# First two edge chunks gathered from raw node features and normalised in place, with the matrix-multiply gather starting at chunk 2

A Trainium2 kernel in Tile, reviewed for correctness before it was run.

## The reference

~~~python
import numpy as np
import jax
import jax.numpy as jnp
def _softmax(x, axis=-1):
    return jax.nn.softmax(x, axis=axis)
def _gelu(x):
    return jax.nn.gelu(x, approximate=True)
def _silu(x):
    return jax.nn.silu(x)
def _sigmoid(x):
    return jax.nn.sigmoid(x)
def _layernorm(x, axis=-1, eps=1e-05):
    m = jnp.mean(x, axis=axis, keepdims=True)
    v = jnp.var(x, axis=axis, keepdims=True)
    return (x - m) / jnp.sqrt(v + eps)
def _scatter_add(tgt, idx, src, axis=0):
    return tgt.at[idx].add(src)
def _segment_sum(src, seg, n):
    return jax.ops.segment_sum(src, seg, n)
kernel_name = 'mk_gnn_preln_d1_gnn_r8_3a1a56'
def setup_inputs(seed: int=0):
    np.random.seed(seed)
    _w = jnp.asarray
    def _rec_inputs():
        import jax
        import jax.numpy as jnp
        _gk = jax.random.key(seed)
        x = -0.0009044 + 1 * jax.random.normal(jax.random.fold_in(_gk, 1), (12500, 32), jnp.float32)
        src = jax.random.randint(jax.random.fold_in(_gk, 2), (400000,), 0, 12500, jnp.int32)
        dst = jax.random.randint(jax.random.fold_in(_gk, 3), (400000,), 0, 12500, jnp.int32)
        _o = jnp.argsort(dst, stable=True)
        src = src[_o]
        dst = dst[_o]
        edge_attr_32 = 0.000196303 + 1.00016 * jax.random.normal(jax.random.fold_in(_gk, 11), (400000, 32), jnp.float32)
        return (x, src, dst, edge_attr_32)
    x, src, dst, edge_attr_32 = _rec_inputs()
    def _L0_gnn_setup():
        import jax, jax.numpy as jnp
        import numpy as np
        N_NODES = 6250
        N_EDGES = 100000
        X_DIM = 32
        E_DIM = 32
        HID = 64
        OUT = 32
        key = jax.random.key(seed)
        ks = jax.random.split(key, 6)
        x = jax.random.normal(ks[0], (N_NODES, X_DIM), dtype=jnp.float32)
        edge_index = jax.random.randint(ks[1], (2, N_EDGES), 0, N_NODES, dtype=jnp.int64)
        edge_attr = jax.random.normal(ks[2], (N_EDGES, E_DIM), dtype=jnp.float32)
        in_dim = 2 * X_DIM + E_DIM
        W1 = jax.random.normal(ks[3], (in_dim, HID), dtype=jnp.float32) * (1.0 / np.sqrt(in_dim))
        b1 = jnp.zeros((HID,), dtype=jnp.float32)
        W2 = jax.random.normal(ks[4], (HID, OUT), dtype=jnp.float32) * (1.0 / np.sqrt(HID))
        b2 = jnp.zeros((OUT,), dtype=jnp.float32)
        return {'x': x, 'edge_index': edge_index, 'edge_attr': edge_attr, 'W1': W1, 'b1': b1, 'W2': W2, 'b2': b2}
    _L0_gnn_all = _L0_gnn_setup()
    _L0_gnn_in = {k: v for k, v in _L0_gnn_all.items() if k in ('W1', 'b1', 'W2', 'b2')}
    del _L0_gnn_all
    return {'x': x, 'src': src, 'dst': dst, 'edge_attr_32': edge_attr_32, 'L0_gnn_W1': _L0_gnn_in['W1'], 'L0_gnn_b1': _L0_gnn_in['b1'], 'L0_gnn_W2': _L0_gnn_in['W2'], 'L0_gnn_b2': _L0_gnn_in['b2']}
def reference(x, src, dst, edge_attr_32, L0_gnn_W1, L0_gnn_b1, L0_gnn_W2, L0_gnn_b2):
    import jax
    import jax.numpy as jnp
    def _L0_gnn_ref(x, edge_index, edge_attr, W1, b1, W2, b2):
        import jax, jax.numpy as jnp
        import numpy as np
        N_NODES = 6250
        N_EDGES = 100000
        X_DIM = 32
        E_DIM = 32
        HID = 64
        OUT = 32
        num_nodes = x.shape[0]
        rol, col = (edge_index[0], edge_index[1])
        e_feat = jnp.concatenate([x[rol], x[col], edge_attr], axis=-1)
        h = jax.nn.relu(e_feat @ W1 + b1)
        v = h @ W2 + b2
        x_cand = jax.ops.segment_max(v, col, num_segments=num_nodes)
        return jnp.maximum(x_cand, x[:, -v.shape[-1]:])
    edge_index = jnp.stack([src, dst])
    h = jnp.maximum(_layernorm(x, axis=-1), 0.0)
    x = x + _L0_gnn_ref(h, edge_index, edge_attr_32, L0_gnn_W1, L0_gnn_b1, L0_gnn_W2, L0_gnn_b2)
    return x
_drawn_inputs = setup_inputs
def setup_inputs(seed=0):
    import zlib
    import numpy as np
    out = dict(_drawn_inputs(seed))
    spreads = {'L0_gnn_b1': (0.0, 0.1), 'L0_gnn_b2': (0.0, 0.1)}
    factors = {}
    for name, (base, spread) in spreads.items():
        noise = np.random.default_rng([zlib.crc32(name.encode()), seed]).standard_normal(out[name].shape)
        drawn = base * np.exp(spread * noise) if base else spread * noise
        out[name] = jnp.asarray(drawn.astype(out[name].dtype))
    for name, factor in factors.items():
        out[name] = (out[name] * factor).astype(out[name].dtype)
    return out
~~~

## The kernel before

This version passed the check below.

~~~python
from contextlib import ExitStack
import concourse.bass as bass
import concourse.tile as tile
from concourse import mybir
from concourse.masks import make_identity
from concourse._compat import with_exitstack
F32 = mybir.dt.float32
F32R = mybir.dt.float32r
F16 = mybir.dt.float16
BF16 = mybir.dt.bfloat16
I32 = mybir.dt.int32
AF = mybir.ActivationFunctionType
ALU = mybir.AluOpType
AX = mybir.AxisListType
DRAM = bass.MemoryType.DRAM
PSUM = bass.MemoryType.PSUM
SP = mybir.EngineType.SP
PE = mybir.EngineType.PE
DVE = mybir.EngineType.DVE
ACT = mybir.EngineType.Activation
P = 128
N = 12500
E = 400000
D = 32
HID = 64
NT = 98
NP = P * NT
NS = 4
W = 32
C = 512
J = C // P
K = C // D
NCH = 196
S = NCH * C
SE = E // NS
TS = S // P
EP = NS * S
KEYS = 4
LOAD = 4
A1 = 7
A0 = NT // A1
MM = 4
MMC = range(NCH - 1)
SOME = 3
AHEAD = 4
BLOCK = 14
NB = NCH // BLOCK
FIRST = 16
PIECE = 2 * A0
GP = 3
ROUND = 12582912.0
LOW = 1e30
BY_ACT = range(A1 - 2, A1)
ZERO = 392
WEIGHTS = 6 * HID + D + P + 1
EPS = 1e-5
def ap(t, offset, dims):
    return bass.AP(tensor=t.tensor, offset=t.offset + offset, ap=dims)
@with_exitstack
def gnn_kernel(ctx, tc, x, src, src_mm, src_t, dst, dst_ext, lo, lo_c, ends_b, edge_attr, weights, w1, w2, b2, out):
    nc = tc.nc
    const = ctx.enter_context(tc.tile_pool(name="const", bufs=1))
    dram = ctx.enter_context(tc.tile_pool(name="dram", bufs=1, space=DRAM))
    gathered = ctx.enter_context(tc.tile_pool(name="gathered", bufs=24))
    h_d = dram.tile([NP, D], F32, name="h_d")
    q_d = dram.tile([NP, HID], F32, name="q_d")
    pen_d = dram.tile([EP], BF16, name="pen_d")
    top_d = [dram.tile([NP, D], F32, name=f"top_d{k}") for k in range(2)]
    key_d = dram.tile([len(MMC) * MM * P], F16, name="key_d")
    acc_d = dram.tile([NP, D], F32, name="acc_d")
    v_d = dram.tile([P, D], F32, name="v_d")
    xs = const.tile([P, NT, D], F32, name="xs")
    x_v = x.rearrange("(p t) f -> p t f", p=P)
    h_v = h_d.rearrange("(p t) f -> p t f", p=P)
    pieces = [slice(k, min(k + PIECE, NT)) for k in range(0, NT, PIECE)]
    nc.scalar.dma_start(xs[:, pieces[GP]], x_v[:, pieces[GP]])
    for k in range(GP):
        (nc.sync, nc.scalar)[k % 2].dma_start(xs[:, pieces[k]], x_v[:, pieces[k]])
    src_i = const.tile([P, NCH, K], I32, name="src_i")
    nc.sync.dma_start(src_i.rearrange("p c t -> p (c t)"), src)
    lo_i = const.tile([1, NCH, NS], I32, name="lo_i")
    nc.sync.dma_start(lo_i, lo_c.rearrange("(o c) s -> o c s", o=1))
    ident = const.tile([P, P], F32, name="ident")
    make_identity(nc, ident)
    counts = const.tile([P, W + A1 + A0], F32, name="counts")
    nc.gpsimd.iota(counts[:, :W], pattern=[[1, W]], base=1, channel_multiplier=0,
                   allow_small_or_imprecise_dtypes=True)
    nc.gpsimd.iota(counts[:, W:W + A1], pattern=[[1, A1]], base=0, channel_multiplier=A1,
                   allow_small_or_imprecise_dtypes=True)
    nc.gpsimd.iota(counts[:, W + A1:], pattern=[[1, A0]], base=0, channel_multiplier=0,
                   allow_small_or_imprecise_dtypes=True)
    below = const.tile([P, NCH], F32, name="below")
    for s in range(NS):
        nc.gpsimd.iota(below[s * W:(s + 1) * W], pattern=[[0, NCH]], base=0, channel_multiplier=-1,
                       allow_small_or_imprecise_dtypes=True)
    key_n = const.tile([P, A1], F32, name="key_n")
    nc.gpsimd.iota(key_n, pattern=[[-1, A1]], base=0, channel_multiplier=-A1,
                   allow_small_or_imprecise_dtypes=True)
    hs = const.tile([P, 2, A1, D, A0], F32R, name="hs")
    place_k = const.tile([P, len(MMC) * MM], F32, name="place_k")
    wt = const.tile([P, WEIGHTS], F32, name="wt")
    nc.scalar.dma_start(wt, weights)
    wq = wt[:, 0:4 * HID]
    w1a = wt[:, 4 * HID:5 * HID]
    w1c = wt[:, 5 * HID:6 * HID]
    w2x = wt[:, 6 * HID:6 * HID + D]
    b2r = wt[:, 6 * HID + D:6 * HID + D + P]
    b1c = wt[:, 6 * HID + D + P:WEIGHTS]
    ones = const.tile([P, 1], F32, name="ones")
    nc.gpsimd.memset(ones, 1.0)
    bad = const.tile([P, NB + 1, 2], F32, name="bad")
    nc.gpsimd.memset(bad[:, NB], 0.0)
    general_i = const.tile([1, 1], I32, name="general_i")
    def gather(c):
        n = min(K - MM * (c in MMC), (SE - c * C) // D)
        parts = []
        for k in range(0, n, SOME):
            parts.append(gathered.tile([P, SOME, D], F32, name="gh"))
            for i in range(min(SOME, n - k)):
                nc.gpsimd.indirect_dma_start(
                    out=parts[-1][:, i, :], out_offset=None, in_=h_d[:, :],
                    in_offset=bass.IndirectOffsetOnAxis(ap=src_i[:, c, k + i:k + i + 1], axis=0))
        return parts
    early = ctx.enter_context(tc.tile_pool(name="early", bufs=2))
    early_ps = ctx.enter_context(tc.tile_pool(name="early_ps", bufs=1, space=PSUM))
    ctx.enter_context(tc.manual_schedule(engines={SP, PE, DVE, ACT}))
    consts = early_ps.tile([P, C], F32, name="consts")[:, :W + A1 + A0]
    count_ps, key_ps, place_ps = consts[:, :W], consts[:, W:W + A1], consts[:, W + A1:]
    nc.vector.tensor_copy(consts, counts)
    keys = {}
    hots = {}
    masks = {}
    mm_rows = {}
    gh = {}
    hts = {}
    loaded_b, ats = {}, {}
    def group(out, of, last=None):
        nc.vector.tensor_scalar(out, of, 1.0 / A0, 0.5 / A0 - 0.5, op0=ALU.mult, op1=ALU.add)
        nc.vector.tensor_scalar(out, out, ROUND, None, op0=ALU.add)
        nc.vector.tensor_scalar(out if last is None else last, out, ROUND, None, op0=ALU.subtract)
    def places(start, stop):
        se = src_i[:, MMC.start + start:MMC.start + stop, K - MM:]
        pk = place_k.rearrange("p (c m) -> p c m", m=MM)[:, start:stop]
        group(pk, se)
        nc.vector.scalar_tensor_tensor(pk, pk, -float(A0), se, op0=ALU.mult, op1=ALU.add)
    def load_keys(c, queue=nc.scalar):
        if c in MMC and c % KEYS == 0:
            n = min(KEYS, MMC.stop - c)
            kb = early.tile([P, KEYS, MM * P], F16, name="kb", bufs=2)
            queue.dma_start(kb[:, :n], ap(key_d, (c - MMC.start) * MM * P,
                                           [[0, P], [MM * P, n], [1, MM * P]]))
            for k in range(n):
                keys[c + k] = kb[:, k]
    def hot_of(c):
        if c not in hots:
            hots[c] = early.tile([P, A1, MM * P], F32R, name="hot", bufs=2)
        return hots[c]
    def one_hots(c, start, stop):
        if c not in MMC:
            return
        n = stop - start
        nc.vector.tensor_tensor(hot_of(c)[:, start:stop], keys[c][:, None, :].to_broadcast([P, n, MM * P]),
                                key_ps[:, start:stop, None].to_broadcast([P, n, MM * P]), op=ALU.is_equal)
    def one_hots_act(c, groups=BY_ACT):
        if c not in MMC:
            return
        for k in groups:
            away = early.tile([P, MM * P], F32, name="away", bufs=2)
            nc.scalar.activation(away, keys[c], AF.Square, bias=key_n[:, k:k + 1])
            nc.scalar.activation(hot_of(c)[:, k], away, AF.Relu, bias=ones, scale=-1.0)
    def mask_of(c):
        if c in MMC:
            masks[c] = early.tile([P, MM, A0], F32, name="mask", bufs=2)
            nc.vector.tensor_tensor(
                masks[c], place_ps[:, None, :].to_broadcast([P, MM, A0]),
                place_k[:, (c - MMC.start) * MM:(c - MMC.start + 1) * MM, None].to_broadcast([P, MM, A0]),
                op=ALU.is_equal)
    def tile(c, m):
        if c not in MMC:
            return
        if m == 0:
            mm_rows[c] = early.tile([P, MM, D], F32, name="gm", bufs=6)
        hot = hots[c]
        e = slice(m * P, (m + 1) * P)
        po = early_ps.tile([P, C], F32, name="pv", bufs=3)[:, :D * A0]
        for k in range(A1):
            for part in range(2):
                nc.tensor.matmul(po, hot[:, k, e], hs[:, part, k].rearrange("p f a -> p (f a)"),
                                 start=(k == 0 and part == 0), stop=(k == A1 - 1 and part == 1))
        of_group = po.rearrange("p (f a) -> p f a", a=A0)
        one = early.tile([P, D, A0], F32, name="one", bufs=2)
        nc.vector.tensor_tensor(one, of_group, masks[c][:, m, None, :].to_broadcast([P, D, A0]), op=ALU.mult)
        nc.vector.tensor_reduce(mm_rows[c][:, m, :], one, axis=AX.X, op=ALU.max)
    def to_features(c, part):
        if c >= NCH:
            return
        if c not in hts:
            hts[c] = early.tile([P, K, D], F32, name="ht", bufs=4)
        ht = hts[c]
        n = min(K - MM * (c in MMC), (SE - c * C) // D)
        if part < J:
            r = slice(part * SOME, min((part + 1) * SOME, n))
            if r.start < n:
                nc.vector.transpose(ht[:, r].rearrange("p k e -> p (k e)"),
                                    gh[c][part][:, :r.stop - r.start].rearrange("p k f -> p (k f)"))
        elif c in MMC:
            nc.vector.transpose(ht[:, n:].rearrange("p k e -> p (k e)"),
                                mm_rows.pop(c).rearrange("p k f -> p (k f)"))
        elif n < K:
            nc.vector.memset(ht[:, n:], 0.0)
    def load_block(b, queue=nc.scalar):
        edges = early.tile([P, 2, NS * BLOCK, J], I32, name="di")
        queue.dma_start(edges, dst[:, b])
        ends = early.tile([P, 2, NS * BLOCK], I32, name="ends")
        queue.dma_start(ends, ap(ends_b, b * 2 * NS * BLOCK, [[0, P], [NS * BLOCK, 2], [1, NS * BLOCK]]))
        loaded_b[b] = edges[:, 0], edges[:, 1], ends[:, 0], ends[:, 1]
    def make_block(b):
        di, dn, lo_b, hi_b = loaded_b.pop(b)
        at = ats[b] = early.tile([P, NS * BLOCK, J], F32, name="at")
        step = early.tile([P, NS * BLOCK, J], F32, name="step", bufs=1)
        wide = early.tile([P, NS * BLOCK], F32, name="wide", bufs=1)
        nc.vector.tensor_tensor(at, di, lo_b[:, :, None].to_broadcast([P, NS * BLOCK, J]), op=ALU.subtract)
        nc.vector.tensor_tensor(step, di, dn, op=ALU.is_gt)
        nc.vector.tensor_reduce(bad[:, b, 0:1], step, axis=AX.XY, op=ALU.max)
        nc.vector.tensor_tensor(step, di, dn, op=ALU.not_equal)
        nc.vector.scalar_tensor_tensor(at, at, 1.0, step, op0=ALU.add, op1=ALU.mult)
        nc.vector.tensor_tensor(wide, hi_b, lo_b, op=ALU.subtract)
        nc.vector.tensor_reduce(bad[:, b, 1:2], wide, axis=AX.X, op=ALU.max)
    again = src_i.rearrange("p c t -> p (c t)").bitcast(F32).rearrange("p (t f) -> p t f", f=D)
    with tc.tile_pool(name="nodes", bufs=1) as pool, tc.tile_pool(name="nodes_ps", bufs=2, space=PSUM) as ps:
        sp = pool.tile([P, len(MMC) * MM], I32, name="sp")
        nc.scalar.dma_start(sp, src_mm)
        load_block(0, nc.sync)
        zero = early.tile([P, ZERO], F32, name="zero", bufs=1)
        nc.gpsimd.memset(zero, 0.0)
        h = pool.tile([P, NT, D], F32, name="h")
        sq = pool.tile([P, NT, D], F32, name="sq")
        eps = pool.tile([P, 1], F32, name="eps")
        nc.gpsimd.memset(eps, EPS)
        half = pool.tile([P, pieces[GP].stop - pieces[GP].start, D // 2], F32, name="half")
        lo_w = pool.tile([P, NCH], I32, name="lo_w")
        nc.scalar.dma_start(lo_w, ap(lo, 0, [[NCH, NS], [0, W], [1, NCH]]))
        shares = [(nc.gpsimd if k == GP else nc.vector, pool.tile([P, 2, PIECE], F32, name=f"st{k}"), r)
                  for k, r in enumerate(pieces)]
        def total(v, out, of):
            if v is nc.vector:
                v.tensor_reduce(out, of, axis=AX.X, op=ALU.add)
                return
            k = D // 2
            v.tensor_tensor(half, of[:, :, :k], of[:, :, k:], op=ALU.add)
            while k > 2:
                k //= 2
                v.tensor_tensor(half[:, :, :k], half[:, :, :k], half[:, :, k:2 * k], op=ALU.add)
            v.tensor_tensor(out[:, :, None], half[:, :, 0:1], half[:, :, 1:2], op=ALU.add)
        for k in (0, 1, GP, 2):
            v, st, r = shares[k]
            n = r.stop - r.start
            total(v, st[:, 0, :n], xs[:, r])
            mean = st[:, 0, :n, None].to_broadcast([P, n, D])
            if v is nc.vector:
                v.scalar_tensor_tensor(h[:, r], mean, -1.0 / D, xs[:, r], op0=ALU.mult, op1=ALU.add)
            else:
                v.tensor_scalar(st[:, 0, :n], st[:, 0, :n], 1.0 / D, None, op0=ALU.mult)
                v.tensor_tensor(h[:, r], xs[:, r], mean, op=ALU.subtract)
            nc.scalar.activation(sq[:, r], h[:, r], AF.Square)
        for v, st, r in shares:
            n = r.stop - r.start
            total(v, st[:, 1, :n], sq[:, r])
            nc.scalar.activation(st[:, 0, :n], st[:, 1, :n], AF.Sqrt, scale=1.0 / D, bias=eps)
        for v, st, r in shares:
            n = r.stop - r.start
            nc.vector.reciprocal(st[:, 1, :n], st[:, 0, :n])
            factor = st[:, 1, :n, None].to_broadcast([P, n, D])
            nc.vector.scalar_tensor_tensor(h[:, r], h[:, r], 0.0, factor, op0=ALU.max, op1=ALU.mult)
            nc.sync.dma_start(h_v[:, r], h[:, r])
        for c in range(2):
            gh[c] = gather(c)
        q_v = q_d.rearrange("(p t) o -> p t o", p=P)
        steps = [[(k, min(4, NT - k)) for k in range(t, min(t + 16, NT), 4)] for t in range(0, NT, 16)]
        hts_q = []
        def q_transpose(i):
            fours = steps[i]
            rows = fours[0][1] * D
            hp = ps.tile([P, 4, P], F32, name="hp")
            for j, (k, n) in enumerate(fours):
                nc.tensor.transpose(hp[:n * D, j], h[:, k:k + n].rearrange("p t f -> p (t f)"), ident)
            hts_q.append(pool.tile([P, 4, P], F32, name="hq", bufs=2))
            nc.vector.tensor_copy(hts_q[i][:rows, :len(fours)], hp[:rows, :len(fours)])
        def q_multiply(i):
            fours = steps[i]
            qs = pool.tile([P, 16, HID], F32, name="qs", bufs=4)
            for j in range(0, len(fours), 2):
                two = fours[j:j + 2]
                pp = ps.tile([P, 8, HID], F32, name="pp", bufs=2)
                for m, (k, n) in enumerate(two):
                    nc.tensor.matmul(pp[:, 4 * m:4 * m + n].rearrange("p t o -> p (t o)"), hts_q[i][:n * D, j + m],
                                     wq[:n * D, :n * HID], start=True, stop=True)
                k, n = two[0][0] - fours[0][0], sum(n for _, n in two)
                nc.scalar.activation(qs[:, k:k + n], pp[:, :n], AF.Copy)
            k, n = fours[0][0], sum(n for _, n in fours)
            nc.sync.dma_start(q_v[:, k:k + n], qs[:, :n])
        def parts_of(k):
            r = pieces[k]
            g = slice(r.start // A0, r.stop // A0)
            return [h[:, r].rearrange("p (g a) f -> p g a f", a=A0)] + \
                [hs[:, part, g].rearrange("p g f a -> p g a f") for part in range(2)]
        def split_1(k):
            hr, h1, _ = parts_of(k)
            nc.scalar.activation(h1, hr, AF.Copy)
        def split_2(k):
            hr, h1, h2 = parts_of(k)
            nc.vector.tensor_tensor(h2, hr, h1, op=ALU.subtract)
        for k in range(2):
            split_1(k)
            q_transpose(k)
        key = pool.tile([P, len(MMC) * MM], F32, name="key")
        key16 = pool.tile([P, len(MMC) * MM], F16, name="key16")
        group(key, sp, key16)
        nc.sync.dma_start(key_d.rearrange("(p e) -> p e", p=P), key16)
        load_keys(0, nc.sync)
        de = pool.tile([P, EP // P + 1], I32, name="de")
        nc.sync.dma_start(de, ap(dst_ext, 0, [[EP // P, P], [1, EP // P + 1]]))
        for i in range(len(steps)):
            q_multiply(i)
            if i + 2 < len(steps):
                q_transpose(i + 2)
            if i < len(pieces):
                split_2(i)
                if i + 2 < len(pieces):
                    split_1(i + 2)
        one_hots(0, 0, BY_ACT.start)
        one_hots_act(0)
        places(0, FIRST)
        mask_of(0)
        nc.vector.tensor_tensor(below, below, lo_w, op=ALU.subtract)
        pen = pool.tile([P, EP // P], BF16, name="pen")
        for k in range(0, EP // P, EP // P // 4):
            r = slice(k, k + EP // P // 4)
            nc.vector.tensor_tensor(pen[:, r], de[:, k + 1:k + 1 + EP // P // 4], de[:, r], op=ALU.not_equal)
            nc.scalar.activation(pen[:, r], pen[:, r], AF.Copy, scale=-LOW)
        nc.sync.dma_start(pen_d.rearrange("(p e) -> p e", p=P), pen)
        tile(0, 0)
        to_features(0, 0)
        one_hots_act(1, range(3, A1))
        one_hots(1, 0, 3)
        mask_of(1)
        for m in range(1, MM):
            tile(0, m)
            to_features(0, m)
        to_features(0, J)
    ea_v = edge_attr.rearrange("s f e -> (s f) e")
    with tc.tile_pool(name="edges", bufs=3) as pool, tc.tile_pool(name="edges_ps", bufs=1, space=PSUM) as ps:
        loaded = {}
        windows = {}
        ofs = {}
        bases = {}
        def load(c, queue=nc.scalar):
            if c % LOAD == 0:
                n = min(LOAD, NCH - c) * C
                ea = pool.tile([P, LOAD * C], F32, name="ea", bufs=2)
                nc.sync.dma_start(ea[:, :n], ea_v[:, c * C:c * C + n])
                db = pool.tile([P, LOAD * C], I32, name="db", bufs=2)
                pb = pool.tile([P, LOAD * C], BF16, name="pb", bufs=2)
                queue.dma_start(db[:, :n], ap(dst_ext, 1 + c * C, [[S, NS], [0, D], [1, n]]))
                queue.dma_start(pb[:, :n], ap(pen_d, c * C, [[S, NS], [0, D], [1, n]]))
                for k in range(c, min(c + LOAD, NCH)):
                    loaded[k] = [t[:, (k - c) * C:(k - c + 1) * C] for t in (ea, db, pb)]
            if c % 2 == 0:
                _, base = nc.values_load_multi_w_load_instructions(
                    lo_i[0:1, c:c + 2], engines=[SP], min_val=0, max_val=N,
                    skip_runtime_bounds_check_because="dst is a node, or N where the host pads")
                for k in range(2):
                    bases[c + k] = base[k * NS:(k + 1) * NS]
            qw = pool.tile([P, HID], F32, name="qw", bufs=8)
            for s in range(NS):
                nc.sync.dma_start(qw[s * W:(s + 1) * W, :], q_d[bass.ds(bases[c][s], W), :])
            windows[c] = qw, bases.pop(c)
        def window_hots(c):
            of = ofs[c] = pool.tile([P, C], F32, name="of", bufs=3)
            nc.scalar.activation(of, loaded[c][1], AF.Square, bias=below[:, c:c + 1])
            nc.scalar.activation(of, of, AF.Relu, bias=ones, scale=-1.0)
        def lasts(c):
            last = pool.tile([P, J, NS, W], F32, name="last", bufs=2)
            at = ats[c // BLOCK].rearrange("p (s c) j -> p s c j", s=NS)[:, :, c % BLOCK].rearrange("p s j -> p j s")
            nc.vector.tensor_tensor(last, count_ps[:, None, None, :].to_broadcast([P, J, NS, W]),
                                    at[:, :, :, None].to_broadcast([P, J, NS, W]), op=ALU.is_equal)
            return last
        def leave_1(c, sm):
            px = early_ps.tile([P, C], F32, name="pv", bufs=3).rearrange("p (j q) -> p j q", j=J)
            for j in range(J):
                nc.tensor.transpose(px[:, j, :], sm[:, j * P:(j + 1) * P], ident)
            so = pool.tile([P, J, P], F32, name="so", bufs=2)
            nc.vector.tensor_tensor(so, px, b2r[:, None, :].to_broadcast([P, J, P]), op=ALU.add)
            return so
        def leave_2(c, so, last):
            pw = early_ps.tile([P, C], F32, name="pv", bufs=3)[:, :2 * D]
            for j in range(J):
                for g in range(2):
                    nc.tensor.matmul(pw[g * 2 * W:(g + 1) * 2 * W],
                                     last[:, j, 2 * g:2 * g + 2].rearrange("p s w -> p (s w)"),
                                     so[:, j, g * 2 * D:(g + 1) * 2 * D], start=(j == 0), stop=(j == J - 1))
            wo = pool.tile([P, 2 * D], F32, name="wo")
            nc.scalar.activation(wo, pw, AF.Copy)
            _, base = windows.pop(c)
            for s in range(NS):
                g = slice(s * W, (s + 1) * W)
                nc.sync.dma_start(top_d[s % 2][bass.ds(base[s], W), :], wo[g, s % 2 * D:(s % 2 + 1) * D])
        def into_ph(ph, pairs, start, stop):
            for s in range(NS):
                g = slice(s * D, (s + 1) * D)
                for x, (w, e) in enumerate(pairs):
                    nc.tensor.matmul(ph[s][x * HID:(x + 1) * HID], w[g], e[g], start=start, stop=stop)
        def edges_into(c):
            if c < NCH:
                ph = [ps.tile([P, C], F32, name=f"ph{s}") for s in range(NS)]
                into_ph(ph, [(w1c, loaded[c + x][0]) for x in range(2)], True, False)
                return ph
        def windows_into(c, ph):
            if c < NCH:
                into_ph(ph, [(windows[c + x][0], ofs.pop(c + x)) for x in range(2)], False, False)
        for c in range(AHEAD):
            load(c, nc.sync)
        make_block(0)
        for c in range(2):
            window_hots(c)
        one_hots_act(2)
        for m in range(MM):
            tile(1, m)
            to_features(1, m)
            if m < 2:
                one_hots(2, *((0, 2), (2, BY_ACT.start))[m])
        to_features(1, J)
        for t in top_d:
            nc.scalar.dma_start(ap(t, 0, [[NT * D, P], [ZERO, NT * D // ZERO], [1, ZERO]]),
                                zero[:, None, :].to_broadcast([P, NT * D // ZERO, ZERO]))
        mask_of(2)
        ph = edges_into(0)
        windows_into(0, ph)
        sm = None
        leave = lambda: None
        for c in range(0, NCH, 2):
            a, b = c + 2, c + 3
            for k in range(a, min(a + 2, NCH)):
                gh[k] = gather(k)
            load_keys(a + 2)
            for k in range(c + AHEAD, min(c + AHEAD + 2, NCH)):
                load(k)
            b_next = (c + 3 * AHEAD) // BLOCK
            if c % LOAD and b_next < NB and b_next not in ats and b_next not in loaded_b:
                load_block(b_next)
            if a == NCH - 2:
                nc.gpsimd.tensor_tensor(again.rearrange("p (g a) f -> p g a f", a=A0),
                                        hs[:, 0].rearrange("p g f a -> p g a f"),
                                        hs[:, 1].rearrange("p g f a -> p g a f"), op=ALU.add)
            tile(a, 0)
            to_features(a, 0)
            ht = [hts.pop(c + x).rearrange("p k e -> p (k e)") for x in range(2)]
            into_ph(ph, [(w1a, ht[x]) for x in range(2)], False, True)
            hid = []
            for s in range(NS):
                hid.append(pool.tile([P, C], F32, name="hid", bufs=6))
                nc.scalar.activation(hid[s], ph[s], AF.Relu, bias=b1c)
            for k in range(a, min(a + 2, NCH)):
                window_hots(k)
            one_hots_act(b)
            one_hots(b, 0, 2)
            tile(a, 1)
            to_features(a, 1)
            one_hots(b, 2, BY_ACT.start)
            mask_of(b)
            tile(a, 2)
            to_features(a, 2)
            last = [lasts(c)]
            ph = edges_into(a)
            pv = [early_ps.tile([P, C], F32, name="pv", bufs=3) for x in range(2)]
            for s in range(NS):
                for x in range(2):
                    g = slice(x * HID, (x + 1) * HID)
                    nc.tensor.matmul(pv[x][s * D:(s + 1) * D], w2x[g], hid[s][g], start=True, stop=True)
            windows_into(a, ph)
            leave()
            sms = []
            for x in range(2):
                before = -LOW if sm is None else sm[:, C - 1:C]
                sm = pool.tile([P, C], F32, name="sm", bufs=3)
                nc.vector.tensor_tensor_scan(sm, loaded.pop(c + x)[2], pv[x], before, op0=ALU.add, op1=ALU.max)
                sms.append(sm)
            tile(a, 3)
            one_hots_act(a + 2)
            to_features(a, 3)
            to_features(a, J)
            so = leave_1(c, sms[0])
            last.append(lasts(c + 1))
            tile(b, 0)
            to_features(b, 0)
            one_hots(a + 2, 0, 2)
            leave_2(c, so, last[0])
            tile(b, 1)
            to_features(b, 1)
            so = leave_1(c + 1, sms[1])
            one_hots(a + 2, 2, BY_ACT.start)
            mask_of(a + 2)
            tile(b, 2)
            to_features(b, 2)
            if c == 2 * AHEAD:
                places(FIRST, len(MMC))
            if (c + 4) % BLOCK == 0 and (c + 4) // BLOCK < NB:
                make_block((c + 4) // BLOCK)
            tile(b, 3)
            to_features(b, 3)
            to_features(b, J)
            if c == (NB - 1) * BLOCK:
                nc.vector.tensor_scalar(bad[:, :NB, 1], bad[:, :NB, 1], float(W), None, op0=ALU.is_ge)
                nc.vector.tensor_tensor(bad[0:1, NB], lo_i[:, NCH - 1, :2], lo_i[:, 0, 2:], op=ALU.subtract)
                nc.vector.tensor_scalar(bad[0:1, NB], bad[0:1, NB], float(-W), None, op0=ALU.is_gt)
                worst = pool.tile([P, 1], F32, name="worst", bufs=1)
                nc.vector.tensor_reduce(worst, bad, axis=AX.XY, op=ALU.max)
                bp = early_ps.tile([P, C], F32, name="pv", bufs=3)[0:1, 0:1]
                nc.tensor.matmul(bp, worst, ones, start=True, stop=True)
                nc.vector.tensor_copy(general_i, bp)
            leave = lambda c=c + 1, so=so, last=last[1]: leave_2(c, so, last)
        leave()
    with tc.tile_pool(name="out", bufs=1) as pool:
        acc = pool.tile([P, NT, D], F32, name="acc")
        part = pool.tile([P, NT, D], F32, name="part")
        top_v = [t.rearrange("(p t) f -> p t f", p=P) for t in top_d]
        flag = nc.values_load(general_i[0:1, 0:1], min_val=0, max_val=P)
        with tc.If(flag > 0):
            with tc.tile_pool(name="general", bufs=1) as gp, tc.tile_pool(name="general_ps", bufs=1, space=PSUM) as ps:
                acc_v = acc_d.rearrange("(p t) f -> p (t f)", p=P)
                nc.vector.memset(acc, 0.0)
                nc.sync.dma_start(acc_v, acc.rearrange("p t f -> p (t f)"))
                lower = gp.tile([P, P], F32, name="lower")
                nc.gpsimd.iota(lower, pattern=[[-1, P]], base=0, channel_multiplier=1,
                               allow_small_or_imprecise_dtypes=True)
                nc.vector.tensor_scalar(lower, lower, 0.0, None, op0=ALU.is_gt)
                w1f = gp.tile([3 * D, HID], F32, name="w1f")
                nc.sync.dma_start(w1f, w1)
                w2f = gp.tile([HID + 1, D], F32, name="w2f")
                nc.sync.dma_start(w2f[:HID], w2)
                nc.sync.dma_start(w2f[HID:], b2[None, :])
                hid = gp.tile([HID + 1, P], F32, name="hid1")
                nc.vector.memset(hid[HID:], 1.0)
                dst_t = dst_ext[1:1 + EP].rearrange("(s t p) -> s t p", s=NS, p=P)
                ea_t = edge_attr.rearrange("s f (t p) -> s t f p", p=P)
                with tc.For_i(0, TS, 1) as i:
                    for s in range(NS):
                        d_ap = dst_t[s, bass.ds(i, 1), :]
                        dc = gp.tile([P, 1], I32, name="dc")
                        dr = gp.tile([P, P], I32, name="dr")
                        sc = gp.tile([P, 1], I32, name="sc")
                        nc.sync.dma_start(dc, d_ap.rearrange("o p -> p o"))
                        nc.sync.dma_start(dr, d_ap.to_broadcast([P, P]))
                        nc.sync.dma_start(sc, src_t[s, bass.ds(i, 1), :].rearrange("o p -> p o"))
                        xg = gp.tile([P, 2 * D], F32, name="xg")
                        for k, idx in ((0, sc), (1, dc)):
                            nc.gpsimd.indirect_dma_start(
                                out=xg[:, k * D:(k + 1) * D], out_offset=None, in_=h_d[:, :],
                                in_offset=bass.IndirectOffsetOnAxis(ap=idx[:, :1], axis=0))
                        xt = gp.tile([3 * D, P], F32, name="xt")
                        nc.sync.dma_start(xt[2 * D:], ea_t[s, bass.ds(i, 1)].rearrange("o f p -> (o f) p"))
                        pg = ps.tile([2 * D, P], F32, name="pg")
                        nc.tensor.transpose(pg, xg, ident)
                        nc.vector.tensor_copy(xt[:2 * D], pg)
                        p1 = ps.tile([HID, P], F32, name="p1")
                        nc.tensor.matmul(p1, w1f, xt, start=True, stop=True)
                        nc.scalar.activation(hid[:HID], p1, AF.Relu, bias=b1c[:HID])
                        p2 = ps.tile([P, D], F32, name="p2")
                        nc.tensor.matmul(p2, hid, w2f, start=True, stop=True)
                        ve = gp.tile([P, D], F32, name="ve")
                        nc.vector.tensor_copy(ve, p2)
                        nc.sync.dma_start(v_d, ve)
                        sb = gp.tile([P, P, D], F32, name="sb")
                        nc.sync.dma_start(sb, v_d[None, :, :].to_broadcast([P, P, D]))
                        dcf = gp.tile([P, 1], F32, name="dcf")
                        nc.vector.tensor_copy(dcf, dc)
                        eq = gp.tile([P, P], F32, name="eq")
                        nc.vector.tensor_scalar(eq, dr, dcf, None, op0=ALU.is_equal)
                        nc.vector.tensor_tensor(sb, sb, eq[:, :, None].to_broadcast([P, P, D]), op=ALU.mult)
                        top = gp.tile([P, D], F32, name="top")
                        nc.vector.tensor_reduce(top, sb.rearrange("p j f -> p f j"), axis=AX.X, op=ALU.max)
                        nc.vector.tensor_tensor(eq, eq, lower, op=ALU.mult)
                        rep = gp.tile([P, 1], F32, name="rep")
                        nc.vector.tensor_reduce(rep, eq, axis=AX.X, op=ALU.max)
                        nc.vector.scalar_tensor_tensor(rep, rep, float(NP), dcf, op0=ALU.mult, op1=ALU.add)
                        to = gp.tile([P, 1], I32, name="to")
                        nc.vector.tensor_copy(to, rep)
                        old = gp.tile([P, D], F32, name="old")
                        nc.gpsimd.indirect_dma_start(
                            out=old, out_offset=None, in_=acc_d[:, :],
                            in_offset=bass.IndirectOffsetOnAxis(ap=dc[:, :1], axis=0))
                        nc.vector.tensor_tensor(top, top, old, op=ALU.max)
                        nc.gpsimd.indirect_dma_start(
                            out=acc_d[:, :], out_offset=bass.IndirectOffsetOnAxis(ap=to[:, :1], axis=0),
                            in_=top, in_offset=None, bounds_check=NP - 1, oob_is_err=False)
                nc.sync.dma_start(acc.rearrange("p t f -> p (t f)"), acc_v)
                nc.vector.memset(part, 0.0)
                for t, of in zip(top_v, (acc, part)):
                    nc.sync.dma_start(t, of)
        for r in pieces:
            nc.sync.dma_start(acc[:, r], top_v[0][:, r])
            nc.scalar.dma_start(part[:, r], top_v[1][:, r])
        out_v = out.rearrange("(p t) f -> p t f", p=P)
        for r in pieces:
            nc.vector.tensor_tensor(acc[:, r], acc[:, r], part[:, r], op=ALU.max)
            nc.vector.tensor_tensor(acc[:, r], acc[:, r], again[:, r], op=ALU.max)
            nc.vector.tensor_tensor(acc[:, r], acc[:, r], xs[:, r], op=ALU.add)
            nc.sync.dma_start(out_v[:, r], acc[:, r])
def kernel(x, src, dst, edge_attr_32, L0_gnn_W1, L0_gnn_b1, L0_gnn_W2, L0_gnn_b2):
    import numpy as np
    import concourse.bacc as bacc
    from concourse.bass_utils import run_bass_kernel_spmd
    x, src, dst, ea = (np.asarray(a) for a in (x, src, dst, edge_attr_32))
    xp = np.zeros((NP, D), x.dtype)
    xp[:N] = x
    def stripes(a, fill):
        out = np.full((NS, S) + a.shape[1:], fill, a.dtype)
        out[:, :SE] = a.reshape((NS, SE) + a.shape[1:])
        return out
    sp = stripes(src, 0)
    dp = stripes(dst, N)
    dn = np.full((NS, S), N, dst.dtype)
    dn[:, :SE - 1] = dp[:, 1:SE]
    dn[:, SE - 1] = NP
    ep = stripes(ea, 0)
    sc = np.ascontiguousarray(sp.reshape(NS, NCH, K, D).transpose(1, 2, 0, 3).reshape(NCH, K, P))
    sm = sc[MMC.start:MMC.stop, K - MM:]
    w1, w2 = np.asarray(L0_gnn_W1), np.asarray(L0_gnn_W2)
    wt = np.zeros((P, WEIGHTS), w1.dtype)
    for a in range(4):
        g = slice(a * D, (a + 1) * D)
        wt[g, a * HID:(a + 1) * HID] = w1[D:2 * D]
        wt[g, 4 * HID:5 * HID] = w1[:D]
        wt[g, 5 * HID:6 * HID] = w1[2 * D:]
        wt[:, 6 * HID + (1 + a) * D:6 * HID + (2 + a) * D] = np.asarray(L0_gnn_b2)
    for a in range(2):
        g = slice(a * HID, (a + 1) * HID)
        wt[g, 6 * HID:6 * HID + D] = w2
        wt[g, WEIGHTS - 1] = np.asarray(L0_gnn_b1)
    arrays = {
        "x": xp,
        "src": np.ascontiguousarray(sc.transpose(2, 0, 1).reshape(P, NCH * K)),
        "src_mm": np.ascontiguousarray(sm.reshape(P, len(MMC) * MM)),
        "src_t": sp.reshape(NS, TS, P),
        "dst": np.ascontiguousarray(np.stack([a.reshape(NS, NB, BLOCK, J, P) for a in (dp, dn)])
                                    .transpose(5, 2, 0, 1, 3, 4).reshape(P, NB, 2, NS * BLOCK, J)),
        "dst_ext": np.concatenate([np.full(1, N, dst.dtype), dp.reshape(-1)]),
        "lo": np.ascontiguousarray(dp[:, ::C]),
        "lo_c": np.ascontiguousarray(dp[:, ::C].T),
        "ends": np.ascontiguousarray(np.stack([dp[:, ::C], dp[:, np.minimum(np.arange(C, S + 1, C), SE) - 1]])
                                     .reshape(2, NS, NB, BLOCK).transpose(2, 0, 1, 3)),
        "edge_attr": np.ascontiguousarray(ep.transpose(0, 2, 1)),
        "weights": wt,
        "w1": np.ascontiguousarray(L0_gnn_W1),
        "w2": np.ascontiguousarray(L0_gnn_W2),
        "b2": np.ascontiguousarray(L0_gnn_b2),
    }
    nc = bacc.Bacc("TRN2", target_bir_lowering=False, num_devices=1)
    args = [
        nc.dram_tensor(f"in_{name}", a.shape, mybir.dt.from_np(a.dtype), kind="ExternalInput").ap()
        for name, a in arrays.items()
    ]
    args.append(nc.dram_tensor("out_0", (NP, D), F32, kind="ExternalOutput").ap())
    with tile.TileContext(nc) as tc:
        gnn_kernel(tc, *args)
    r = run_bass_kernel_spmd(nc, [{f"in_{name}": a for name, a in arrays.items()}], core_ids=[0])
    return r.results[0]["out_0"][:N]
~~~

## The change

The gathers for chunks 0 and 1 no longer wait for the normalised table `h_d`. They fetch rows of `x` as soon as a small first piece of `src_i` has landed, and layer norm and ReLU are applied to the gathered rows. These steps are interleaved with the `q_d` computation, and the one-hot gather now covers chunks 2 to 194. The Pool share of the node norm is dropped so that Pool can issue gathers from the start, and the gather ring shrinks to make room for the new tiles.

~~~diff
--- before.py
+++ after.py
@@ -29,8 +29,9 @@
 W = 32
 C = 512
 J = C // P
 K = C // D
+HALF = K // 2
 NCH = 196
 S = NCH * C
 SE = E // NS
 TS = S // P
@@ -39,9 +40,9 @@
 LOAD = 4
 A1 = 7
 A0 = NT // A1
 MM = 4
-MMC = range(NCH - 1)
+MMC = range(2, NCH - 1)
 SOME = 3
 AHEAD = 4
 BLOCK = 14
 NB = NCH // BLOCK
@@ -60,25 +61,26 @@
 def gnn_kernel(ctx, tc, x, src, src_mm, src_t, dst, dst_ext, lo, lo_c, ends_b, edge_attr, weights, w1, w2, b2, out):
     nc = tc.nc
     const = ctx.enter_context(tc.tile_pool(name="const", bufs=1))
     dram = ctx.enter_context(tc.tile_pool(name="dram", bufs=1, space=DRAM))
-    gathered = ctx.enter_context(tc.tile_pool(name="gathered", bufs=24))
+    gathered = ctx.enter_context(tc.tile_pool(name="gathered", bufs=20))
     h_d = dram.tile([NP, D], F32, name="h_d")
     q_d = dram.tile([NP, HID], F32, name="q_d")
     pen_d = dram.tile([EP], BF16, name="pen_d")
     top_d = [dram.tile([NP, D], F32, name=f"top_d{k}") for k in range(2)]
     key_d = dram.tile([len(MMC) * MM * P], F16, name="key_d")
     acc_d = dram.tile([NP, D], F32, name="acc_d")
     v_d = dram.tile([P, D], F32, name="v_d")
+    src_i = const.tile([P, NCH, K], I32, name="src_i")
+    nc.sync.dma_start(src_i[:, :MMC.start].rearrange("p c t -> p (c t)"), src[:, :MMC.start * K])
     xs = const.tile([P, NT, D], F32, name="xs")
     x_v = x.rearrange("(p t) f -> p t f", p=P)
     h_v = h_d.rearrange("(p t) f -> p t f", p=P)
     pieces = [slice(k, min(k + PIECE, NT)) for k in range(0, NT, PIECE)]
     nc.scalar.dma_start(xs[:, pieces[GP]], x_v[:, pieces[GP]])
     for k in range(GP):
         (nc.sync, nc.scalar)[k % 2].dma_start(xs[:, pieces[k]], x_v[:, pieces[k]])
-    src_i = const.tile([P, NCH, K], I32, name="src_i")
-    nc.sync.dma_start(src_i.rearrange("p c t -> p (c t)"), src)
+    nc.sync.dma_start(src_i[:, MMC.start:].rearrange("p c t -> p (c t)"), src[:, MMC.start * K:])
     lo_i = const.tile([1, NCH, NS], I32, name="lo_i")
     nc.sync.dma_start(lo_i, lo_c.rearrange("(o c) s -> o c s", o=1))
     ident = const.tile([P, P], F32, name="ident")
     make_identity(nc, ident)
@@ -121,8 +123,16 @@
                     out=parts[-1][:, i, :], out_offset=None, in_=h_d[:, :],
                     in_offset=bass.IndirectOffsetOnAxis(ap=src_i[:, c, k + i:k + i + 1], axis=0))
         return parts
     early = ctx.enter_context(tc.tile_pool(name="early", bufs=2))
+    raws = []
+    for i in range(2 * MMC.start):
+        raws.append(early.tile([P, HALF, D], F32, name="xg", bufs=2 * MMC.start))
+        for k in range(HALF):
+            nc.gpsimd.indirect_dma_start(
+                out=raws[i][:, k, :], out_offset=None, in_=x[:, :],
+                in_offset=bass.IndirectOffsetOnAxis(ap=src_i[:, i // 2, i % 2 * HALF + k:i % 2 * HALF + k + 1],
+                                                    axis=0))
     early_ps = ctx.enter_context(tc.tile_pool(name="early_ps", bufs=1, space=PSUM))
     ctx.enter_context(tc.manual_schedule(engines={SP, PE, DVE, ACT}))
     consts = early_ps.tile([P, C], F32, name="consts")[:, :W + A1 + A0]
     count_ps, key_ps, place_ps = consts[:, :W], consts[:, W:W + A1], consts[:, W + A1:]
@@ -143,9 +153,9 @@
         pk = place_k.rearrange("p (c m) -> p c m", m=MM)[:, start:stop]
         group(pk, se)
         nc.vector.scalar_tensor_tensor(pk, pk, -float(A0), se, op0=ALU.mult, op1=ALU.add)
     def load_keys(c, queue=nc.scalar):
-        if c in MMC and c % KEYS == 0:
+        if c in MMC and (c - MMC.start) % KEYS == 0:
             n = min(KEYS, MMC.stop - c)
             kb = early.tile([P, KEYS, MM * P], F16, name="kb", bufs=2)
             queue.dma_start(kb[:, :n], ap(key_d, (c - MMC.start) * MM * P,
                                            [[0, P], [MM * P, n], [1, MM * P]]))
@@ -236,46 +246,51 @@
         h = pool.tile([P, NT, D], F32, name="h")
         sq = pool.tile([P, NT, D], F32, name="sq")
         eps = pool.tile([P, 1], F32, name="eps")
         nc.gpsimd.memset(eps, EPS)
-        half = pool.tile([P, pieces[GP].stop - pieces[GP].start, D // 2], F32, name="half")
         lo_w = pool.tile([P, NCH], I32, name="lo_w")
         nc.scalar.dma_start(lo_w, ap(lo, 0, [[NCH, NS], [0, W], [1, NCH]]))
-        shares = [(nc.gpsimd if k == GP else nc.vector, pool.tile([P, 2, PIECE], F32, name=f"st{k}"), r)
-                  for k, r in enumerate(pieces)]
-        def total(v, out, of):
-            if v is nc.vector:
-                v.tensor_reduce(out, of, axis=AX.X, op=ALU.add)
-                return
-            k = D // 2
-            v.tensor_tensor(half, of[:, :, :k], of[:, :, k:], op=ALU.add)
-            while k > 2:
-                k //= 2
-                v.tensor_tensor(half[:, :, :k], half[:, :, :k], half[:, :, k:2 * k], op=ALU.add)
-            v.tensor_tensor(out[:, :, None], half[:, :, 0:1], half[:, :, 1:2], op=ALU.add)
+        shares = [(pool.tile([P, 2, PIECE], F32, name=f"st{k}"), r) for k, r in enumerate(pieces)]
+        def total(out, of):
+            nc.vector.tensor_reduce(out, of, axis=AX.X, op=ALU.add)
+        def norm_1(st, sq, h, of):
+            n = of.shape[1]
+            total(st[:, 0, :n], of)
+            nc.vector.scalar_tensor_tensor(h, st[:, 0, :n, None].to_broadcast([P, n, D]), -1.0 / D, of,
+                                           op0=ALU.mult, op1=ALU.add)
+            nc.scalar.activation(sq, h, AF.Square)
+        def norm_2(st, sq):
+            n = sq.shape[1]
+            total(st[:, 1, :n], sq)
+            nc.scalar.activation(st[:, 0, :n], st[:, 1, :n], AF.Sqrt, scale=1.0 / D, bias=eps)
+        def norm_3(st, h):
+            n = h.shape[1]
+            nc.vector.reciprocal(st[:, 1, :n], st[:, 0, :n])
+            nc.vector.scalar_tensor_tensor(h, h, 0.0, st[:, 1, :n, None].to_broadcast([P, n, D]),
+                                           op0=ALU.max, op1=ALU.mult)
+        raw_st, raw_sq = {}, {}
+        def raw_1(i):
+            raw_st[i] = early.tile([P, 2, HALF], F32, name="xt", bufs=2)
+            raw_sq[i] = early.tile([P, HALF, D], F32, name="xq", bufs=1)
+            norm_1(raw_st[i], raw_sq[i], raws[i], raws[i])
+        def raw_2(i):
+            norm_2(raw_st[i], raw_sq[i])
+        def raw_3(i):
+            norm_3(raw_st[i], raws[i])
+            c = i // 2
+            if c not in hts:
+                hts[c] = early.tile([P, K, D], F32, name="ht", bufs=4)
+            nc.vector.transpose(hts[c][:, i % 2 * HALF:(i % 2 + 1) * HALF].rearrange("p k e -> p (k e)"),
+                                raws[i].rearrange("p k f -> p (k f)"))
         for k in (0, 1, GP, 2):
-            v, st, r = shares[k]
-            n = r.stop - r.start
-            total(v, st[:, 0, :n], xs[:, r])
-            mean = st[:, 0, :n, None].to_broadcast([P, n, D])
-            if v is nc.vector:
-                v.scalar_tensor_tensor(h[:, r], mean, -1.0 / D, xs[:, r], op0=ALU.mult, op1=ALU.add)
-            else:
-                v.tensor_scalar(st[:, 0, :n], st[:, 0, :n], 1.0 / D, None, op0=ALU.mult)
-                v.tensor_tensor(h[:, r], xs[:, r], mean, op=ALU.subtract)
-            nc.scalar.activation(sq[:, r], h[:, r], AF.Square)
-        for v, st, r in shares:
-            n = r.stop - r.start
-            total(v, st[:, 1, :n], sq[:, r])
-            nc.scalar.activation(st[:, 0, :n], st[:, 1, :n], AF.Sqrt, scale=1.0 / D, bias=eps)
-        for v, st, r in shares:
-            n = r.stop - r.start
-            nc.vector.reciprocal(st[:, 1, :n], st[:, 0, :n])
-            factor = st[:, 1, :n, None].to_broadcast([P, n, D])
-            nc.vector.scalar_tensor_tensor(h[:, r], h[:, r], 0.0, factor, op0=ALU.max, op1=ALU.mult)
+            st, r = shares[k]
+            norm_1(st, sq[:, r], h[:, r], xs[:, r])
+        for st, r in shares:
+            norm_2(st, sq[:, r])
+        for st, r in shares:
+            norm_3(st, h[:, r])
             nc.sync.dma_start(h_v[:, r], h[:, r])
-        for c in range(2):
-            gh[c] = gather(c)
+        raw_1(0)
         q_v = q_d.rearrange("(p t) o -> p t o", p=P)
         steps = [[(k, min(4, NT - k)) for k in range(t, min(t + 16, NT), 4)] for t in range(0, NT, 16)]
         hts_q = []
         def q_transpose(i):
@@ -316,39 +331,34 @@
         key = pool.tile([P, len(MMC) * MM], F32, name="key")
         key16 = pool.tile([P, len(MMC) * MM], F16, name="key16")
         group(key, sp, key16)
         nc.sync.dma_start(key_d.rearrange("(p e) -> p e", p=P), key16)
-        load_keys(0, nc.sync)
+        load_keys(MMC.start, nc.sync)
         de = pool.tile([P, EP // P + 1], I32, name="de")
         nc.sync.dma_start(de, ap(dst_ext, 0, [[EP // P, P], [1, EP // P + 1]]))
         for i in range(len(steps)):
             q_multiply(i)
             if i + 2 < len(steps):
                 q_transpose(i + 2)
+            if i < 6:
+                (raw_2, raw_3, raw_1)[i % 3](i // 3 + i % 3 // 2)
             if i < len(pieces):
                 split_2(i)
                 if i + 2 < len(pieces):
                     split_1(i + 2)
-        one_hots(0, 0, BY_ACT.start)
-        one_hots_act(0)
+        raw_2(2)
+        one_hots(2, 0, BY_ACT.start)
+        raw_3(2)
+        one_hots_act(2)
         places(0, FIRST)
-        mask_of(0)
+        mask_of(2)
         nc.vector.tensor_tensor(below, below, lo_w, op=ALU.subtract)
         pen = pool.tile([P, EP // P], BF16, name="pen")
         for k in range(0, EP // P, EP // P // 4):
             r = slice(k, k + EP // P // 4)
             nc.vector.tensor_tensor(pen[:, r], de[:, k + 1:k + 1 + EP // P // 4], de[:, r], op=ALU.not_equal)
             nc.scalar.activation(pen[:, r], pen[:, r], AF.Copy, scale=-LOW)
         nc.sync.dma_start(pen_d.rearrange("(p e) -> p e", p=P), pen)
-        tile(0, 0)
-        to_features(0, 0)
-        one_hots_act(1, range(3, A1))
-        one_hots(1, 0, 3)
-        mask_of(1)
-        for m in range(1, MM):
-            tile(0, m)
-            to_features(0, m)
-        to_features(0, J)
     ea_v = edge_attr.rearrange("s f e -> (s f) e")
     with tc.tile_pool(name="edges", bufs=3) as pool, tc.tile_pool(name="edges_ps", bufs=1, space=PSUM) as ps:
         loaded = {}
         windows = {}
@@ -422,21 +432,16 @@
             load(c, nc.sync)
         make_block(0)
         for c in range(2):
             window_hots(c)
-        one_hots_act(2)
-        for m in range(MM):
-            tile(1, m)
-            to_features(1, m)
-            if m < 2:
-                one_hots(2, *((0, 2), (2, BY_ACT.start))[m])
-        to_features(1, J)
+        raw_1(3)
         for t in top_d:
             nc.scalar.dma_start(ap(t, 0, [[NT * D, P], [ZERO, NT * D // ZERO], [1, ZERO]]),
                                 zero[:, None, :].to_broadcast([P, NT * D // ZERO, ZERO]))
-        mask_of(2)
         ph = edges_into(0)
         windows_into(0, ph)
+        raw_2(3)
+        raw_3(3)
         sm = None
         leave = lambda: None
         for c in range(0, NCH, 2):
             a, b = c + 2, c + 3
~~~

## The check

The check is the build for the chip, then a run in the instruction-level simulator with its race detector on. The run must end, and the outputs must be finite and agree with the reference within bounds. The ways it can end:

A. it passes
B. a data race: two accesses to the same memory (SBUF, PSUM or DRAM) that nothing orders, a PSUM bank conflict among them
C. a semaphore race: a wait that different increments can meet, or an increment or clear that is not ordered with a wait and can change what the wait sees
D. deadlock or hang: instructions wait on each other for ever, whether the build finds the cycle, the simulator stops, or the run times out
E. NaN or inf turns up in an output or on the way
F. wrong values: finite, but they differ from the reference by more than the check allows
G. a read of memory that was never written or still holds another tile's data, or an access out of bounds
H. the build refuses the kernel: no space, an operand or instruction that the hardware rules do not allow, or a check of the builder such as low-precision accumulation
I. the chip stops the program with an error

## The review, before the run

**Index ranges, checked and safe.**
- `MMC = range(2, NCH - 1)` has 193 chunks. `key_d`, `src_mm`, `sp`, `key` and `place_k` all use `len(MMC)`, and every offset subtracts `MMC.start`.
- `load_keys` fires at c = 2, 6, ..., 194. `load_keys(MMC.start, nc.sync)` makes the first, and the loop calls `load_keys(a + 2)` with even arguments from 4, so each is reached. The last has n = 1 and ends exactly at 193·512.
- `places(0, FIRST)` covers chunks 2..17. The rest is filled at c = 8, before `mask_of(18)` at c = 14.

**Raw path order, safe.**
- `(raw_2, raw_3, raw_1)[i % 3](i // 3 + i % 3 // 2)` for i = 0..5 gives raw_2(0), raw_3(0), raw_1(1), raw_2(1), raw_3(1), raw_1(2). Then come raw_2(2), raw_3(2), and raw_1/2/3(3) in the edges block.
- The single `xq` slot is read by raw_2(i) before raw_1(i+1) writes it. Two `xt` slots are enough.
- Each `ht` half is filled before `into_ph` at c = 0. `hot`, `mask` and `kb` rotate as before.

**Numerics, safe.** The raw path computes x − sum/D, then the square, the root with eps, the reciprocal, and max(·,0) times factor. These are the node formulas. The in-place `scalar_tensor_tensor` has identical input and output patterns. Chunks 0 and 1 contain no padded edges.

**Source index load, safe.** The two `src_i` DMAs write disjoint columns, and the raw gathers read only the first part. `again` overwrites `src_i` much later.

**PSUM, safe.** `consts` 1 + `pv` 3 + `hp`/`pp` 4 = 8 banks. In the edges phase `ph0..3` replace the last four.

**Lifetime, doubtful.** `eps = pool.tile([P, 1], F32, name="eps")` belongs to the `nodes` pool. `raw_2(3)` runs inside the `edges` pool, after `nodes` has closed, and `norm_2` still passes `bias=eps`. `zero`, which is also needed there, was deliberately placed in `early`. The possible outcomes are:
- a refusal by the builder;
- a slot cycle: the `edges` space waits for `eps` to be released, while ACT must run `window_hots` (which writes `of` in `edges`) before `raw_2(3)`;
- a read of bytes that an edges tile now owns.

**SBUF space, doubtful.** Bytes per partition, padded to 32:
- `const`: `hs` 25088, `src_i` 12544, `xs` 12544, `lo_i` 3136, `place_k` 3104, `wt` 2208, small tiles about 1760. Total 60384.
- `gathered`: 20·384 = 7680.
- `early` before the change: `hot` 28672, `kb` 8192, `ht` 8192, `away` 4096, `one` 3584, `di` 3584, `gm` 3072, `at` 1792, `zero` 1568, others 2464. Total 65216.
- `early` additions: `xg` 4·1024, `xq` 1024, `xt` 128, which is 5248. New total 70464.
- `edges`: `ea` 16384, `db` 16384, `hid` 12288, `pb` 8192, `of` 6144, `sm` 6144, `last` 4096, `so` 4096, `qw` 2048, `wo` 768, `worst` 32. Total 76576.

The Trainium skill's SBUF page gives 224 KiB active less a 16 KiB descriptor scratch, about 212992 bytes usable.

The nodes phase needs 60384 + 7680 + 70464 + about 73920 = 212448, which just fits. The edges phase needs 60384 + 7680 + 70464 + 76576 = 215104, about 2100 bytes too many. The old edges phase needed 211424, with only 1568 spare.

Cutting the gather ring from 24 to 20 returns 1536 of the 5248 added bytes. Dropping `half` helps only the nodes phase. `xg`, `xt` and `xq` sit in `early`, so they are held through the whole edge loop although they are dead once it starts.

**Least trusted place:** the new `early` tiles together with the `edges` pool, then `bias=eps` in `raw_2(3)`. Both point to a failure at build time. It passes only if the usable space is larger than documented and the late `eps` use is tolerated.

Chances: A 0.15, B 0.04, C 0.01, D 0.14, E 0.02, F 0.02, G 0.11, H 0.50, I 0.01.

Forecast: H

## The result

The version was refused by the build.

~~~text
ValueError: Not enough space for pool "edges" with 74.78125 kb per partition, max_allocated=0 in MemoryType.SB. There was 72.5625 kb per partition left
  Pool allocated at kernel.py:362
  line 670, in kernel: gnn_kernel(tc, *args)
~~~

## The repair

A later version passed the same check. Against the failing version:

~~~diff
--- before.py
+++ after.py
@@ -62,7 +62,7 @@
     nc = tc.nc
     const = ctx.enter_context(tc.tile_pool(name="const", bufs=1))
     dram = ctx.enter_context(tc.tile_pool(name="dram", bufs=1, space=DRAM))
-    gathered = ctx.enter_context(tc.tile_pool(name="gathered", bufs=20))
+    gathered = ctx.enter_context(tc.tile_pool(name="gathered", bufs=18))
     h_d = dram.tile([NP, D], F32, name="h_d")
     q_d = dram.tile([NP, HID], F32, name="q_d")
     pen_d = dram.tile([EP], BF16, name="pen_d")
@@ -110,6 +110,8 @@
     b1c = wt[:, 6 * HID + D + P:WEIGHTS]
     ones = const.tile([P, 1], F32, name="ones")
     nc.gpsimd.memset(ones, 1.0)
+    eps = const.tile([P, 1], F32, name="eps")
+    nc.gpsimd.memset(eps, EPS)
     bad = const.tile([P, NB + 1, 2], F32, name="bad")
     nc.gpsimd.memset(bad[:, NB], 0.0)
     general_i = const.tile([1, 1], I32, name="general_i")
@@ -125,13 +127,15 @@
         return parts
     early = ctx.enter_context(tc.tile_pool(name="early", bufs=2))
     raws = []
-    for i in range(2 * MMC.start):
-        raws.append(early.tile([P, HALF, D], F32, name="xg", bufs=2 * MMC.start))
+    def raw_gather(i):
+        raws.append(early.tile([P, HALF, D], F32, name="xg", bufs=3))
         for k in range(HALF):
             nc.gpsimd.indirect_dma_start(
                 out=raws[i][:, k, :], out_offset=None, in_=x[:, :],
                 in_offset=bass.IndirectOffsetOnAxis(ap=src_i[:, i // 2, i % 2 * HALF + k:i % 2 * HALF + k + 1],
                                                     axis=0))
+    for i in range(3):
+        raw_gather(i)
     early_ps = ctx.enter_context(tc.tile_pool(name="early_ps", bufs=1, space=PSUM))
     ctx.enter_context(tc.manual_schedule(engines={SP, PE, DVE, ACT}))
     consts = early_ps.tile([P, C], F32, name="consts")[:, :W + A1 + A0]
@@ -245,8 +249,6 @@
         nc.gpsimd.memset(zero, 0.0)
         h = pool.tile([P, NT, D], F32, name="h")
         sq = pool.tile([P, NT, D], F32, name="sq")
-        eps = pool.tile([P, 1], F32, name="eps")
-        nc.gpsimd.memset(eps, EPS)
         lo_w = pool.tile([P, NCH], I32, name="lo_w")
         nc.scalar.dma_start(lo_w, ap(lo, 0, [[NCH, NS], [0, W], [1, NCH]]))
         shares = [(pool.tile([P, 2, PIECE], F32, name=f"st{k}"), r) for k, r in enumerate(pieces)]
@@ -270,16 +272,15 @@
         raw_st, raw_sq = {}, {}
         def raw_1(i):
             raw_st[i] = early.tile([P, 2, HALF], F32, name="xt", bufs=2)
-            raw_sq[i] = early.tile([P, HALF, D], F32, name="xq", bufs=1)
+            if i // 2 not in hts:
+                hts[i // 2] = early.tile([P, K, D], F32, name="ht", bufs=4)
+            raw_sq[i] = hts[i // 2][:, i % 2 * HALF:(i % 2 + 1) * HALF]
             norm_1(raw_st[i], raw_sq[i], raws[i], raws[i])
         def raw_2(i):
             norm_2(raw_st[i], raw_sq[i])
         def raw_3(i):
             norm_3(raw_st[i], raws[i])
-            c = i // 2
-            if c not in hts:
-                hts[c] = early.tile([P, K, D], F32, name="ht", bufs=4)
-            nc.vector.transpose(hts[c][:, i % 2 * HALF:(i % 2 + 1) * HALF].rearrange("p k e -> p (k e)"),
+            nc.vector.transpose(raw_sq[i].rearrange("p k e -> p (k e)"),
                                 raws[i].rearrange("p k f -> p (k f)"))
         for k in (0, 1, GP, 2):
             st, r = shares[k]
@@ -341,6 +342,8 @@
                 q_transpose(i + 2)
             if i < 6:
                 (raw_2, raw_3, raw_1)[i % 3](i // 3 + i % 3 // 2)
+            if i == 1:
+                raw_gather(3)
             if i < len(pieces):
                 split_2(i)
                 if i + 2 < len(pieces):
~~~

## Which parts matter

Each of these was run through the same check:

- only the part of the repair at lines 128 to 135 (from `for i in range(2 * MMC.start):`) of the failing version: was refused by the build ("IndexError: list index out of range /   line 672, in kernel: gnn_kernel(tc, *args) /   line 438, in gnn_kernel: raw_1(3)")
- the repair without its part at lines 248 to 249 (from `eps = pool.tile([P, 1], F32, name="eps")`) of the failing version: deadlocked ("DeadlockException: Deadlock detected! / Tile gh_1371 (needed by I-1374, InstDMACopy from kernel.py::124) is waiting for a slot of tag 'gh' (without tag= or offset=, a tile's tag is its name) of pool 'gathered' (bufs=18); all of that tag's slots are held by gh_1004, gh_1014, gh_1024, gh_1351, gh_1361, gh_572, gh_582, gh_592, gh_602, gh_612, gh_622, gh_632, gh_642, gh_954, gh_964, gh_974, gh_984, gh_994. / If the tiles on a line above must be live at the same time, raise bufs= for their tag or give some of them another tag.")
- the repair without its part at lines 279 to 344 (from `c = i // 2`) of the failing version: was refused by the build ("IndexError: list index out of range /   line 674, in kernel: gnn_kernel(tc, *args) /   line 440, in gnn_kernel: raw_1(3)")
- only the part of the repair at lines 65 to 65 (from `gathered = ctx.enter_context(tc.tile_pool(name="gathered", bufs=20))`) of the failing version: was refused by the build, as before
- only the part of the repair at lines 113 to 113 (from `bad = const.tile([P, NB + 1, 2], F32, name="bad")`) of the failing version: was refused by the build, as before
- only the part of the repair at lines 273 to 273 (from `raw_sq[i] = early.tile([P, HALF, D], F32, name="xq", bufs=1)`) of the failing version: was refused by the build, as before

## Why

**Fault.** The new tiles in `early` leave too little SBUF for the `edges` pool. `early` is opened with `ctx.enter_context`, so it stays open while `edges` is in use. Its new tags cost, per partition:

- `xg`: `[P, HALF, D]` F32 is 8·32·4 = 1024 bytes, with `bufs=2 * MMC.start` = 4 slots: 4096.
- `xq`: one slot of 1024.
- `xt`: 64 bytes, two slots: 128.

That is 5248 bytes. Cutting `gathered` from 24 to 20 slots returns 4·384 = 1536. The shorter `place_k` returns 32 after padding. The net growth is 3680.

**The message.** 74.78125 kb is 76576 bytes wanted by `edges`, and 72.5625 kb is 74304 bytes left. The shortfall is 2272. Going back 3680 bytes, the earlier version had 77984 left and 1408 spare, which is why it built. Dropping `half` frees space only in `nodes`, and `nodes` is not the pool refused.

**What removes it.** Three cuts:

- `gathered` from 20 to 18: 768 bytes.
- `xg` from four slots to three: 1024 bytes.
- Squares written into half of `ht` instead of `xq`: 1024 bytes.

These total 2816, less 32 for `eps` in `const`, so 2784 against 2272. The first and third were each run alone and refused as before. No two of the three reach 2272, so by this count all three are needed. With the other two cuts, `bufs=19` for `gathered` should also fit, with 128 bytes spare (not run).

This is a cure: less memory is live. `xq` was never needed beside `ht`, because the `ht` half stays free until the transpose in `raw_3` overwrites it. Three `xg` slots are enough because `raw_gather(3)` comes at `i == 1`, after `raw_3(0)`, the last use of the first slot's tile. That call belongs to the cut. Without it, both part runs stop at `raw_1(3)` with "IndexError: list index out of range" and say nothing about space.

**A second fault behind the first.** The `eps` lines do not make room. With the rest of the repair but `eps = pool.tile(...)` still in place, that line rebinds `eps` to the `nodes` tile, and the build deadlocks.

In code order, `eps` is written in `nodes`. After the `nodes` block, the first `edges` tiles are written by `load` and `window_hots`. Then `raw_2(3)` reads `eps` on ACT. Read from the code, `edges` wants the space of `nodes`, which `eps` holds until `raw_2(3)` has run. `raw_2(3)` stands on ACT behind `window_hots`, whose `of` is an `edges` tile, and ACT is in `manual_schedule`. Pool's gathers need only `h_d`, `src_i` and free slots, so they run ahead until all 18 `gh` slots are held and `gh_1371` waits. Raising `bufs` for `gh`, as the tool suggests, would not break that cycle (not run).

Adding the `const` `eps` alone was refused as before.

**Not settled.** The tool names only the `gh` wait, not the `eps` link. Whether `edges` waits for all of `nodes` or only for the bytes under `eps` is not shown.

## On a chip

No program was built, so nothing would run on a chip. The limit is not only the checker's: the Trainium skill's SBUF page gives 224 KiB active per partition on trn2 with 16 KiB set aside for DMA descriptors, and by the review's count this layout would run into that set-aside, which the kernel's GpSimd gathers rely on.

## The review in hindsight

The review was right. The step that decided it was adding up every pool open during the edge loop, instead of stopping at the `nodes` phase, where the change had freed `half`. Its figure for `edges`, 76576 bytes, is exactly the tool's 74.78125 kb. It also saw that `xg`, `xt` and `xq` "sit in `early`, so they are held through the whole edge loop".

It put the excess at "about 2100 bytes"; the tool gives 2272. The 160 bytes of difference lie in the estimate of the other pools ("small tiles about 1760") or in the usable size, and they do not touch the result.

The `eps` doubt was real too, but the review left three outcomes open. The run that kept `eps` in `nodes` ended in a deadlock, and the review's second outcome describes the cycle the code suggests: `edges` space waiting for `eps` while ACT must pass `window_hots` first. ACT standing in `manual_schedule` and `window_hots(c)` coming before `raw_2(3)` were grounds to prefer that outcome before any run.

## What to carry to other kernels

When tiles are added to a pool that stays open for the whole kernel, add up SBUF per partition for every later phase, not only for the phase that uses the tiles. Space freed in a pool that closes earlier does not help a later one. When a helper defined in one pool's block is called after that block, check which pool owns every tile it reads: a late reader on an engine with a fixed order can keep the old pool's space while that engine waits for the new pool. A deadlock message may name a ring that merely filled up, so look past it for what stopped the consumers.
